# A change to a kernel

A Trainium2 kernel in raw Bass. Each change is traced through the code before it is run; then its result is given, and at the end why.

## The inputs

From the reference program:

~~~python
kernel_name = 'mk_macaron_d1_jaxref_r4_5df440'
~~~

The reference program's inputs, by name, type and shape:

~~~text
L0_attn_x: float32 [1, 4096, 256]
L0_attn_wq: float32 [256, 256]
L0_attn_bq: float32 [256]
L0_attn_wk: float32 [256, 256]
L0_attn_bk: float32 [256]
L0_attn_wv: float32 [256, 256]
L0_attn_bv: float32 [256]
L0_attn_wo: float32 [256, 256]
L0_attn_bo: float32 [256]
L0_ffn_wqkv: float32 [2, 256, 1536]
L0_ffn_q_scale: float32 [2, 64]
L0_ffn_k_scale: float32 [2, 64]
L0_ffn_wo: float32 [2, 512, 256]
L0_ffn_ln_g: float32 [2, 256]
L0_ffn_ln_b: float32 [2, 256]
L0_ffn_w1: float32 [2, 256, 1364]
L0_ffn_b1: float32 [2, 1364]
L0_ffn_w2: float32 [2, 682, 256]
L0_ffn_b2: float32 [2, 256]
~~~

## The kernel

This version passes the check below. Parts that the changes do not touch are left out, as marked.

~~~python
from collections import namedtuple
from contextlib import ExitStack
import numpy as np
import concourse.bass as bass
from concourse import mybir
F32 = mybir.dt.float32
BF16 = mybir.dt.bfloat16
ALU = mybir.AluOpType
ACT = mybir.ActivationFunctionType
AX = mybir.AxisListType
P = 128
D = 256
KC = D // P
S = 4096
NT = S // P
DEPTH = 2
WH = 8
WD = 64
# ... lines 19 to 21 left out
NH = 16
HD = D // NH
GT = 4
NG = NT // GT
GW = GT * P
# ... lines 27 to 30 left out
def tile_at(pair, before, odd, ahead=0):
    p, slot = pair + (odd + ahead) // 2, (odd + ahead) % 2
    return Tile(2 * p + slot, 2 * (p + before) + slot, slot, p + before)
def exists(pair, odd, ahead):
    return not isinstance(pair, int) or 0 <= 2 * pair + odd + ahead < NT
def pass_gate(eng, sem, semaphore, value):
    eng.wait_ge(semaphore, value)
    eng.sem_inc(sem.gates_passed, 1)
# ... lines 39 to 46 left out
def window_attention(nc, m, sem, before):
    with ExitStack() as ctx:
        def sb(name, shape, dt=F32):
            return ctx.enter_context(nc.sbuf_tensor(name + m.tag, shape, dt))
        def ps(name, shape, dt=F32):
            return ctx.enter_context(nc.psum_tensor(name + m.tag, shape, dt))
        X, h = m.X, sb("h", [P, 2, D])
# ... lines 54 to 65 left out
        scores = sb("scores", [P, WH, 2 * P])
        smax = sb("smax", [P, 2, WH])
        nbias = sb("nbias", [P, 2, WH])
        probs = sb("probs", [P, 2, WH, 2 * P])
# ... lines 70 to 83 left out
        def _(sp):
# ... lines 85 to 87 left out
            def load(pair, odd):
                a = tile_at(pair, before, odd)
                if exists(pair, odd, -2):
                    sp.wait_ge(sem.hT_made, a.count - 1)
                    sp.wait_ge(sem.rope_made, a.count - 1)
                nc.sync.dma_start(h[:, a.slot, 0:P], X[:, a.place, 0:P]).then_inc(sem.h_in[a.slot], 16)
                nc.sync.dma_start(h[1:P, a.slot, P:D], X[0:P - 1, a.place, P:D]).then_inc(sem.h_in[a.slot], 16)
                last = m.zeros[0:1, 0:P] if not exists(pair, odd, -1) else X[P - 1:P, a.place - 1, P:D]
# ... lines 96 to 99 left out
            with sp.Fori(1, NT // 2) as pair:
# ... lines 101 to 105 left out
        def _(pe):
            def step(pair, odd):
# ... lines 108 to 110 left out
                if is_cur:
                    pe.wait_ge(sem.qk_rotated, cur.count + 1)
                    for c, slot in ((0, QT), (1, KT)):
                        if is_prv:
                            pe.wait_ge(sem.masked, WH * prv.count + 4 + 2 * c)
                        for j in range(WH // 2):
                            mm = nc.tensor.transpose(ring[:, slot, j * P:(j + 1) * P], qk[:, c, j * P:(j + 1) * P], m.ident[:])
                        mm.then_inc(sem.qkT_made, 1)
                if is_nxt2:
# ... lines 120 to 122 left out
                    elif is_nxt:
                        pe.wait_ge(sem.hT_copied, nxt.count + 1)
                    for c in range(KC):
                        mm = nc.tensor.transpose(ring[:, HT, c * P:(c + 1) * P], h[:, nxt2.slot, c * P:(c + 1) * P], m.ident[:])
                    mm.then_inc(sem.hT_made, 1)
                if is_prv:
                    for n in range(4):
# ... lines 130 to 136 left out
                        for i in range(2):
                            for b in range(2):
                                mm = nc.tensor.transpose(ring[:, PT[n], (2 * i + b) * P:(2 * i + b + 1) * P],
                                                         probs[:, prv.slot, HEAD_ORDER[2 * n + i], b * P:(b + 1) * P], m.ident[:])
                        mm.then_inc(sem.pT_made, 1)
                if is_cur:
# ... lines 143 to 146 left out
                    for half in range(2):
                        if is_prv:
                            pe.wait_ge(sem.pT_copied, 4 * prv.count + 2 * half + 2)
                        for n in range(4):
                            head = 4 * half + n
                            row = WD * (head % 2)
                            mm = nc.tensor.matmul(ring[:, SC[2 * half + n % 2], (n // 2) * 2 * P:(n // 2 + 1) * 2 * P],
# ... lines 154 to 178 left out
                if is_prv:
# ... lines 180 to 182 left out
                    for j in range(INNER // P):
                        mm = nc.tensor.transpose(out_ps[:, j * P:(j + 1) * P], o[:, j * P:(j + 1) * P], m.ident[:])
# ... lines 185 to 199 left out
        def _(act):
            def step(pair, odd):
                cur, nxt, nxt2, prv = (tile_at(pair, before, odd, k) for k in (0, 1, 2, -1))
                is_cur, is_nxt, is_nxt2, is_prv = (exists(pair, odd, k) for k in (0, 1, 2, -1))
                if is_cur:
                    act.wait_ge(sem.qkT_made, 2 * cur.count + 1)
                    nc.scalar.copy(qT[:], ring[:, QT].rearrange("p (j t) -> p j t", t=P)).then_inc(sem.qkT_copied, 1)
                    act.wait_ge(sem.qkT_made, 2 * cur.count + 2)
                    nc.scalar.copy(kT[:, :, cur.slot], ring[:, KT].rearrange("p (j t) -> p j t", t=P)).then_inc(sem.qkT_copied, 1)
                if is_nxt2:
                    act.wait_ge(sem.hT_made, nxt2.count + 1)
                    nc.scalar.copy(hT[:, nxt2.slot], ring[:, HT, 0:D].rearrange("p (c t) -> p c t", t=P)).then_inc(sem.hT_copied, 1)
                if is_prv:
                    for n in range(4):
                        act.wait_ge(sem.pT_made, 4 * prv.count + n + 1)
                        a = HEAD_ORDER[2 * n]
                        nc.scalar.copy(probsT[:, a:a + 3:2], ring[:, PT[n]].rearrange("p (i b t) -> p i b t", i=2, b=2)).then_inc(sem.pT_copied, 1)
                if is_cur:
                    for n, head in enumerate(HEAD_ORDER):
                        if n % 4 == 0:
                            act.wait_ge(sem.nbias_made, 2 * cur.count + n // 4 + 1)
                        nc.scalar.activation(probs[:, cur.slot, head], scores[:, head], ACT.Exp,
# ... lines 222 to 231 left out
        def _(dve):
            def step(pair, odd):
                cur, nxt, nxt2, prv = (tile_at(pair, before, odd, k) for k in (0, 1, 2, -1))
                is_cur, is_nxt, is_nxt2, is_prv = (exists(pair, odd, k) for k in (0, 1, 2, -1))
                if is_cur:
                    mask = m.mask_first if not is_prv else m.masks[:, cur.slot]
                    for n, head in enumerate(HEAD_ORDER):
                        if n % 2 == 0:
                            pass_gate(dve, sem, sem.scores_made, 4 * cur.count + n // 2 + 1)
                        c = n % 2
                        nc.vector.tensor_tensor_reduce(out=scores[:, head], in0=ring[:, SC[n // 2], c * 2 * P:(c + 1) * 2 * P], in1=mask,
                                                       scale=1.0, scalar=-3e38, op0=ALU.add, op1=ALU.max,
# ... lines 244 to 262 left out
                if is_nxt:
# ... lines 264 to 277 left out
                    nc.vector.tensor_reduce(ssq[:, nxt.slot], squares[:].rearrange("p c (h d) -> p (c h) d", d=WD), AX.X, ALU.add).then_inc(sem.ssq_made, 1)
                if is_prv:
                    dve.wait_ge(sem.out_made, prv.count + 1)
                    nc.vector.tensor_tensor(X[:, prv.place], X[:, prv.place], out_ps[:, 0:D], ALU.add).then_inc(sem.x_added, 1)
            stepped(dve, step, -2, NT)
        @block.gpsimd
        def _(pool):
# ... lines 285 to 290 left out
            def step(pair, odd):
# ... lines 292 to 298 left out
                pass_gate(pool, sem, sem.ssq_made, nxt.count + 1)
# ... lines 300 to 304 left out
                nc.gpsimd.tensor_tensor(turned[:, 1], turned[:, 1], crossed[:, 1], ALU.add).then_inc(sem.k_turned, 1)
                nc.gpsimd.tensor_tensor(qk[:, 0], turned[:, 0], crossed[:, 0], ALU.add)
# ... lines 307 to 313 left out
def mlp(nc, m, sem, before):
    widths = [min(P, HID - c * P) for c in range(NC)]
    with ExitStack() as ctx:
        def sb(name, shape, dt=F32):
            return ctx.enter_context(nc.sbuf_tensor(name + m.tag, shape, dt))
        def ps(name, shape, dt=F32):
            return ctx.enter_context(nc.psum_tensor(name + m.tag, shape, dt))
        X, h = m.X, sb("mh", [P, GT, D])
# ... lines 322 to 326 left out
        hT = sb("mhT", [P, KC, GW])
        gate = sb("gate", [P, 2, GW])
        u = sb("u", [P, NC, GW])
        xb = sb("xb", [P, GT, D])
        turn_ps = ps("turn_ps", [P, 2, 4, P])
        ag_ps = ps("ag_ps", [P, 2, 2, GW])
        y_ps = ps("y_ps", [P, 2, 512])
        block = ctx.enter_context(nc.Block())
        def groups(eng, body):
            with eng.Fori(0, NG - 1) as g:
                body(g, before + g, True)
            body(NG - 1, before + NG - 1, False)
        @block.sync
        def _(sp):
            def load(g, count, first):
                if not first:
                    sp.wait_ge(sem.ln_applied, GT * count)
                nc.sync.dma_start(h[:, :, 0:P], X[:, bass.ds(g * GT, GT), 0:P]).then_inc(sem.mh_in, 16)
                nc.sync.dma_start(h[1:P, :, P:D], X[0:P - 1, bass.ds(g * GT, GT), P:D]).then_inc(sem.mh_in, 16)
                before_group = m.zeros[0:1, 0:P] if first else X[P - 1:P, g * GT - 1, P:D]
                nc.sync.dma_start(h[0:1, 0, P:D], before_group).then_inc(sem.mh_in, 16)
                nc.sync.dma_start(h[0:1, 1:GT, P:D], X[P - 1:P, bass.ds(g * GT, GT - 1), P:D]).then_inc(sem.mh_in, 16)
            load(0, before, True)
            with sp.Fori(1, NG) as g:
                load(g, before + g, False)
        @block.tensor
        def _(pe):
            def turn(count):
                for t in range(GT):
# ... lines 356 to 358 left out
                    for c in range(KC):
                        mm = nc.tensor.transpose(turn_ps[:, t % 2, c], hn[:, t, c * P:(c + 1) * P], m.ident[:])
# ... lines 361 to 363 left out
            def body(g, count, more):
                pe.wait_ge(sem.mhT_copied, GT * count + GT)
                for c, w in enumerate(widths):
                    if c >= 2:
                        pe.wait_ge(sem.u_made, NC * count + c - 1)
                    for half in range(2):
                        for k in range(KC):
                            mm = nc.tensor.matmul(ag_ps[0:w, c % 2, half], m.w1[:, k, half * HID + c * P:half * HID + c * P + w],
                                                  hT[:, k], start=(k == 0), stop=(k == KC - 1))
                    mm.then_inc(sem.ag_made, 1)
                if more:
# ... lines 375 to 386 left out
        def _(act):
            act.wait_ge(sem.w_mlp_in, m.w_mlp_count(before))
            def body(g, count, more):
# ... lines 390 to 396 left out
        def _(dve):
            def layernorm(count):
# ... lines 399 to 401 left out
                for t in range(GT):
                    pass_gate(dve, sem, sem.stats_made, GT * count + t + 1)
# ... lines 404 to 407 left out
            def hidden(c, w, count):
                dve.wait_ge(sem.gelu_made, NC * count + c + 1)
                nc.vector.scalar_tensor_tensor(out=u[0:w, c], in0=ag_ps[0:w, c % 2, 0], scalar=m.b1[0:w, 0, c:c + 1],
                                               in1=gate[0:w, c % 2], op0=ALU.add, op1=ALU.mult).then_inc(sem.u_made, 1)
            def copy_turned(t, count):
                dve.wait_ge(sem.mhT_made, GT * count + t + 1)
                for k in range(KC):
                    mm = nc.vector.tensor_scalar(hT[:, k, t * P:(t + 1) * P], turn_ps[:, t % 2, k],
                                                 m.ln[:, 0, k:k + 1], m.ln[:, 1, k:k + 1], ALU.mult, ALU.add)
                mm.then_inc(sem.mhT_copied, 1)
            dve.wait_ge(sem.w_mlp_in, m.w_mlp_count(before))
            layernorm(before)
            for t in range(GT):
                copy_turned(t, before)
            def body(g, count, more):
                for c, w in enumerate(widths):
                    if c == 2 and more:
                        layernorm(count + 1)
                    if c == 0 and not isinstance(count, int) or c == 0 and count > before:
                        dve.wait_ge(sem.y_made, GT * count)
                    hidden(c, w, count)
                if more:
                    for t in range(GT):
                        copy_turned(t, count + 1)
                for t in range(GT):
# ... lines 433 to 435 left out
                    nc.vector.tensor_tensor(X[:, g * GT + t], xb[:, t], y_ps[:, t % 2, 0:D], ALU.add).then_inc(sem.mx_added, 1)
            groups(dve, body)
        @block.gpsimd
        def _(pool):
            def rstds(count):
                pass_gate(pool, sem, sem.mv_made, GT * count + GT)
                nc.gpsimd.tensor_scalar(shifted_var[:], mv[:, :, 1], EPS, None, ALU.add).then_inc(sem.eps_added, 1)
# ... lines 443 to 446 left out
            def body(g, count, more):
                if not isinstance(count, int) or count > before:
                    pool.wait_ge(sem.mx_added, GT * count)
                nc.gpsimd.tensor_tensor(xb[:], X[:, bass.ds(g * GT, GT)], m.b2[:].unsqueeze(1).broadcast_to([P, GT, D]), ALU.add).then_inc(sem.xb_made, 1)
                if more:
# ... lines 452 to 455 left out
def rejoin(nc, m, sem, base, scale, store, normalise):
    X = m.X
    with ExitStack() as ctx:
        def sb(name, shape, dt=F32):
            return ctx.enter_context(nc.sbuf_tensor(name + m.tag, shape, dt))
# ... lines 461 to 469 left out
        def chunk(dram, q):
            return dram.rearrange("(t p) d -> p t d", p=P)[:, q * CT:(q + 1) * CT]
        block = ctx.enter_context(nc.Block())
        @block.sync
        def _(sp):
            for q in range(NQ if base is not None else 0):
                if scale is None:
                    nc.sync.dma_start(X[:, q * CT:(q + 1) * CT], chunk(base, q)).then_inc(base_in[q], 16)
                    continue
                if q >= 2:
                    sp.wait_ge(joined, q - 1)
                nc.sync.dma_start(part[:, q % 2], chunk(base, q)).then_inc(base_in[q], 16)
        @block.scalar
        def _(act):
            if store is not None:
                for q in range(NQ):
                    act.wait_ge(joined, q + 1)
                    nc.scalar.dma_start(chunk(store, q), X[:, q * CT:(q + 1) * CT]).then_inc(stored[q], 16)
# ... lines 488 to 490 left out
        def _(dve):
            if scale is not None:
                for q in range(NQ):
                    dve.wait_ge(base_in[q], 16)
                    x = X[:, q * CT:(q + 1) * CT].rearrange("p t d -> p (t d)")
                    nc.vector.scalar_tensor_tensor(out=x, in0=x, scalar=scale, in1=part[:, q % 2].rearrange("p t d -> p (t d)"),
                                                   op0=ALU.mult, op1=ALU.add).then_inc(joined, 1)
            if normalise:
                for q in range(NQ):
                    if scale is None and base is not None:
                        dve.wait_ge(base_in[q], 16)
                    elif scale is not None:
# ... lines 503 to 505 left out
                    for t in range(CT):
                        nc.vector.bn_stats(stats[:, t], X[:, q * CT + t]).then_inc(stats_made, 1)
# ... lines 508 to 511 left out
                    for t in range(CT):
                        nc.vector.tensor_scalar(X[:, q * CT + t], X[:, q * CT + t], mv[:, t, 0:1], rstd[:, t:t + 1],
                                                ALU.subtract, ALU.mult)
        @block.gpsimd
        def _(pool):
            if normalise:
                for q in range(NQ):
                    pool.wait_ge(mv_made, CT * (q + 1))
                    nc.gpsimd.tensor_scalar(shifted_var[:], mv[:, :, 1], EPS, None, ALU.add).then_inc(eps_added, 1)
                    pool.wait_ge(eps_added, q + 1)
                    nc.gpsimd.tensor_tensor(rstd[:], shifted_var[:], m.minus_half[:, 0:CT], ALU.pow).then_inc(rstd_made, 1)
def project_heads(nc, m, sem):
    X = m.X
    with ExitStack() as ctx:
        def sb(name, shape, dt=F32):
            return ctx.enter_context(nc.sbuf_tensor(name, shape, dt))
        def ps(name, shape, dt=F32):
            return ctx.enter_context(nc.psum_tensor(name, shape, dt))
        names = """c_w_in c_xT_made c_xT_copied qk_summed v_summed v_biased qk_biased turned_made crossed_made rot_made high_made
            rest_made mid_made parts_made partsT_made partsT_copied""".split()
# ... lines 532 to 538 left out
        tab = sb("c_tab", [P, 2, 2, 2, HD])
# ... lines 540 to 553 left out
        def _(sp):
            nc.sync.dma_start(w[:], m.cwqkv_dram).then_inc(w_in, 16)
            nc.sync.dma_start(bias[:], m.cbias_dram.partition_broadcast(P)).then_inc(w_in, 16)
            def load(pair, odd):
                a = tile_at(pair, 0, odd)
                if exists(pair, odd, -2):
                    sp.wait_ge(xT_made, a.count - 1)
                    sp.wait_ge(crossed_made, a.count - 1)
                    sp.wait_ge(turned_made, a.count - 1)
                nc.sync.dma_start(x[:, a.slot], X[:, a.place]).then_inc(tile_in[a.slot], 16)
                nc.sync.dma_start(tab[:, a.slot], m.crope_dram[a.place]).then_inc(tile_in[a.slot], 16)
            def store(pair, odd):
                a = tile_at(pair, 0, odd)
                sp.wait_ge(partsT_copied, 2 * a.count + 2)
# ... lines 568 to 571 left out
            with sp.Fori(2, NT // 2) as pair:
# ... lines 573 to 577 left out
            for slot in range(2):
                sp.wait_ge(parts_out[slot], 16 * (NT // 2))
        @block.tensor
        def _(pe):
            def step(pair, odd):
                if exists(pair, odd, 1):
# ... lines 584 to 587 left out
                    for c in range(KC):
                        mm = nc.tensor.transpose(xT_ps[:, c * P:(c + 1) * P], x[:, a.slot, c * P:(c + 1) * P], m.ident[:])
# ... lines 590 to 604 left out
                if exists(pair, odd, -2):
                    a = tile_at(pair, 0, odd, -2)
                    pe.wait_ge(parts_made, a.count + 1)
                    for qk in range(2):
                        if exists(pair, odd, -3):
                            pe.wait_ge(partsT_copied, 2 * a.count)
                        for n in range(6):
                            mm = nc.tensor.transpose(partsT_ps[:, qk, n], parts[:, a.slot, qk, n // 2, (n % 2) * P:(n % 2 + 1) * P], m.identb[:])
# ... lines 613 to 615 left out
        def _(act):
            def step(pair, odd):
                if exists(pair, odd, 1):
                    a = tile_at(pair, 0, odd, 1)
                    act.wait_ge(xT_made, a.count + 1)
                    nc.scalar.copy(xT[:, a.slot], xT_ps[:, 0:D].rearrange("p (c t) -> p c t", t=P)).then_inc(xT_copied, 1)
                if exists(pair, odd, -1):
                    a = tile_at(pair, 0, odd, -1)
                    act.wait_ge(rot_made, a.count + 1)
                    if exists(pair, odd, -3):
                        act.wait_ge(partsT_made, 2 * a.count - 2)
                    nc.scalar.copy(parts[:, a.slot, :, 0], rot[:, a.slot]).then_inc(high_made, 1)
                    act.wait_ge(rest_made, a.count + 1)
                    nc.scalar.copy(parts[:, a.slot, :, 1], rest[:, a.slot]).then_inc(mid_made, 1)
                if exists(pair, odd, -2):
                    a = tile_at(pair, 0, odd, -2)
                    if exists(pair, odd, -4):
                        act.wait_ge(parts_out[a.slot], 16 * a.turn)
                    for qk in range(2):
                        act.wait_ge(partsT_made, 2 * a.count + 1 + qk)
                        nc.scalar.copy(partsT[:, a.slot, 6 * qk:6 * qk + 6], partsT_ps[:, qk, 0:6]).then_inc(partsT_copied, 1)
            stepped(act, step, -1, NT + 1)
        @block.vector
        def _(dve):
            dve.wait_ge(w_in, 32)
            def step(pair, odd):
                if exists(pair, odd, 0):
                    a = tile_at(pair, 0, odd)
                    dve.wait_ge(qk_summed, a.count + 1)
                    if exists(pair, odd, -2):
                        dve.wait_ge(crossed_made, a.count - 1)
                    nc.vector.tensor_tensor(qkb[:, a.slot].rearrange("p c n -> p (c n)"), qk_ps[:], bias[:, 0:2 * D], ALU.add).then_inc(qk_biased, 1)
                    pass_gate(dve, sem, v_summed, a.count + 1)
                    nc.vector.tensor_tensor(m.V[:, a.place, :, 0:HD], v_ps[:, 0:D].rearrange("p (h d) -> p h d", d=HD),
                                            bias[:, 2 * D:3 * D].rearrange("p (h d) -> p h d", d=HD), ALU.add).then_inc(v_biased, 1)
                    if exists(pair, odd, -2):
                        dve.wait_ge(rot_made, a.count - 1)
                    dve.wait_ge(tile_in[a.slot], 32 * a.turn + 32)
                    dve.wait_ge(qk_biased, a.count + 1)
                    nc.vector.tensor_tensor(turned[:, a.slot].rearrange("p c (h d) -> p c h d", d=HD),
                                            qkb[:, a.slot].rearrange("p c (h d) -> p c h d", d=HD),
                                            tab[:, a.slot, :, 0].unsqueeze(2).broadcast_to([P, 2, NH, HD]), ALU.mult).then_inc(turned_made, 1)
                if exists(pair, odd, -1):
                    a = tile_at(pair, 0, odd, -1)
                    dve.wait_ge(high_made, a.count + 1)
                    nc.vector.tensor_tensor(rest[:, a.slot], rot[:, a.slot], parts[:, a.slot, :, 0], ALU.subtract).then_inc(rest_made, 1)
                    dve.wait_ge(mid_made, a.count + 1)
                    nc.vector.tensor_tensor(parts[:, a.slot, :, 2], rest[:, a.slot], parts[:, a.slot, :, 1], ALU.subtract).then_inc(parts_made, 1)
            stepped(dve, step, -1, NT + 1)
        @block.gpsimd
        def _(pool):
            nc.gpsimd.memset(m.V[:, :, :, HD:HD + 1], 1.0)
            def step(pair, odd):
                if not exists(pair, odd, 0):
                    return
                a = tile_at(pair, 0, odd)
                pool.wait_ge(tile_in[a.slot], 32 * a.turn + 32)
                pool.wait_ge(qk_biased, a.count + 1)
                if exists(pair, odd, -2):
                    pool.wait_ge(rot_made, a.count - 1)
                pairs = lambda t: t.rearrange("p c (n two) -> p c n two", two=2)
                for c in range(2):
                    for e in range(2):
                        mm = nc.gpsimd.tensor_tensor(
                            crossed[:, a.slot, c].rearrange("p (h n two) -> p h n two", two=2, h=NH)[:, :, :, e],
                            qkb[:, a.slot, c].rearrange("p (h n two) -> p h n two", two=2, h=NH)[:, :, :, 1 - e],
                            tab[:, a.slot, c, 1].rearrange("p (n two) -> p n two", two=2)[:, :, e].unsqueeze(1).broadcast_to([P, NH, HD // 2]), ALU.mult)
                mm.then_inc(crossed_made, 1)
                pool.wait_ge(crossed_made, a.count + 1)
                pool.wait_ge(turned_made, a.count + 1)
                if exists(pair, odd, -2):
                    pool.wait_ge(parts_made, a.count - 1)
                nc.gpsimd.tensor_tensor(rot[:, a.slot], turned[:, a.slot], crossed[:, a.slot], ALU.add).then_inc(rot_made, 1)
            stepped(pool, step, -1, NT + 1)
Q_PARTS = [0, 0, 0, 1, 1, 2]
K_PARTS = [0, 1, 2, 0, 1, 0]
# ... lines 692 to 719 stand in the diff
        max_parts = sb("d_max_parts", [P, 3, NT], BF16)
        maxT = sb("d_maxT", [3 * NT, P], BF16)
        st = ps("d_st", [P, 2, 2, GW])
        s_ps = ps("d_s", [P, 2, GW])
        o_ps = ps("d_o", [P, 2, 512])
        block = ctx.enter_context(nc.Block())
        def heads(eng, body):
            with eng.Fori(0, NH // 2 - 1) as pair:
                for b in range(2):
                    body(2 * pair + b, b, True)
            body(NH - 2, 0, True)
            body(NH - 1, 1, False)
        @block.sync
        def _(sp):
            def load(h, b):
                for n, part in enumerate(Q_PARTS):
                    nc.sync.dma_start(q[n * HD:(n + 1) * HD, b], m.parts_dram[part, bass.ds(h * HD, HD)]).then_inc(stack_in[b], 16)
                for n, part in enumerate(K_PARTS):
                    nc.sync.dma_start(k[n * HD:(n + 1) * HD, b], m.parts_dram[3 + part, bass.ds(h * HD, HD)]).then_inc(stack_in[b], 16)
            def max_rows(h, b):
                sp.wait_ge(maxT_copied, h + 1)
                nc.sync.dma_start(m.max_dram.rearrange("a (t c) -> (a t) c", c=P), maxT[:]).then_inc(max_row_in, 16)
                sp.wait_ge(max_row_in, 16 * h + 16)
                nc.sync.dma_start(q[SROWS:MROWS, b], m.max_dram).then_inc(max_in, 16)
            load(0, 0)
            load(1, 1)
            max_rows(0, 0)
            def body(h, b, more):
# ... lines 748 to 779 stand in the diff
                if n == 0:
                    pe.wait_ge(max_in, 16 * h + 16)
                pe.wait_ge(exp_made, FREE_ST + len(PAIRS) * h + n - 1)
                for j in range(2):
                    diagonal = j0 >= GT * g
                    mm = nc.tensor.matmul(st[:, n % 2, j, col:GW], k[0:MROWS, b, (j0 + j) * P:(j0 + j + 1) * P],
                                          q[0:MROWS, b, g * GW + col:(g + 1) * GW], start=True, stop=not diagonal)
                    if diagonal:
# ... lines 788 to 842 stand in the diff
                dve.wait_ge(max_made, 4 * h + 2)
                nc.vector.tensor_tensor(max_rest[:], neg_max[:], max_parts[:, 0], ALU.subtract).then_inc(max_made, 1)
                dve.wait_ge(max_made, 4 * h + 3)
# ... lines 846 to 891 stand in the diff
    with ExitStack() as ctx:
        def sb(name, shape, dt=F32):
            return ctx.enter_context(nc.sbuf_tensor(name, shape, dt))
        def ps(name, shape, dt=F32):
            return ctx.enter_context(nc.psum_tensor(name, shape, dt))
        names = "e_w_in recip_made o_made oT_made oT_copied y_made base_made joined".split()
        w_in, recip_made, o_made, oT_made, oT_copied, y_made, base_made, joined = (ctx.enter_context(nc.semaphore("e_" + n)) for n in names)
        mid_in, late_out = ([ctx.enter_context(nc.semaphore(f"e_{n}{i}")) for i in range(2)] for n in ("mid_in", "late_out"))
        w = sb("e_w", [P, KC, D])
        bias = sb("e_bias", [P, D])
        recip = sb("e_recip", [P, 2, NH])
        o = sb("e_o", [P, 2, D])
        oT = sb("e_oT", [P, 2, KC, P])
        mid = sb("e_mid", [P, 2, D])
        base = sb("e_base", [P, 2, D])
        late = sb("e_late", [P, 2, D])
        oT_ps = ps("e_oT_ps", [P, 2, 512])
        y_ps = ps("e_y_ps", [P, 2, 512])
        block = ctx.enter_context(nc.Block())
        @block.sync
        def _(sp):
            nc.sync.dma_start(w[:], m.cwo_dram).then_inc(w_in, 16)
            nc.sync.dma_start(bias[:], m.cbo_dram.partition_broadcast(P)).then_inc(w_in, 16)
            def load(pair, odd):
                a = tile_at(pair, 0, odd)
                if exists(pair, odd, -2):
                    sp.wait_ge(base_made, a.count - 1)
                nc.sync.dma_start(mid[:, a.slot], m.mid_dram[bass.ts(a.place, P)]).then_inc(mid_in[a.slot], 16)
            for s in range(2):
                load(s // 2, s % 2)
            with sp.Fori(1, NT // 2) as pair:
                for odd in range(2):
                    load(pair, odd)
        @block.tensor
        def _(pe):
            def step(pair, odd):
                if exists(pair, odd, 0):
                    a = tile_at(pair, 0, odd)
                    pe.wait_ge(o_made, a.count + 1)
                    if exists(pair, odd, -2):
                        pe.wait_ge(oT_copied, a.count - 1)
                    for c in range(KC):
                        mm = nc.tensor.transpose(oT_ps[:, a.slot, c * P:(c + 1) * P], o[:, a.slot, c * P:(c + 1) * P], m.ident[:])
                    mm.then_inc(oT_made, 1)
                if exists(pair, odd, -1):
                    a = tile_at(pair, 0, odd, -1)
                    pe.wait_ge(oT_copied, a.count + 1)
                    if exists(pair, odd, -3):
                        pe.wait_ge(joined, a.count - 1)
                    else:
                        pe.wait_ge(w_in, 32)
                    for c in range(KC):
                        mm = nc.tensor.matmul(y_ps[:, a.slot, 0:D], oT[:, a.slot, c], w[:, c], start=(c == 0), stop=(c == KC - 1))
                    mm.then_inc(y_made, 1)
            stepped(pe, step, 0, NT)
        @block.scalar
        def _(act):
            def step(pair, odd):
                if exists(pair, odd, 0):
                    a = tile_at(pair, 0, odd)
                    act.wait_ge(oT_made, a.count + 1)
                    if exists(pair, odd, -2):
                        act.wait_ge(y_made, a.count - 1)
                    nc.scalar.copy(oT[:, a.slot], oT_ps[:, a.slot, 0:D].rearrange("p (c t) -> p c t", t=P)).then_inc(oT_copied, 1)
                if exists(pair, odd, -1):
                    a = tile_at(pair, 0, odd, -1)
                    act.wait_ge(joined, a.count + 1)
                    nc.scalar.dma_start(m.late_dram[bass.ts(a.place, P)], late[:, a.slot]).then_inc(late_out[a.slot], 16)
            stepped(act, step, 0, NT)
            for slot in range(2):
                act.wait_ge(late_out[slot], 16 * (NT // 2))
        @block.vector
        def _(dve):
            def step(pair, odd):
                if exists(pair, odd, 0):
                    a = tile_at(pair, 0, odd)
                    nc.vector.reciprocal(recip[:, a.slot], m.O[:, a.place, :, HD]).then_inc(recip_made, 1)
                    pass_gate(dve, sem, recip_made, a.count + 1)
                    if exists(pair, odd, -2):
                        pass_gate(dve, sem, oT_made, a.count - 1)
                    nc.vector.tensor_tensor(o[:, a.slot].rearrange("p (h d) -> p h d", d=HD), m.O[:, a.place, :, 0:HD],
                                            recip[:, a.slot].unsqueeze(2).broadcast_to([P, NH, HD]), ALU.mult).then_inc(o_made, 1)
                if exists(pair, odd, -1):
# ... lines 975 to 979 left out
                    nc.vector.tensor_tensor(late[:, a.slot], base[:, a.slot], y_ps[:, a.slot, 0:D], ALU.add).then_inc(joined, 1)
                    pass_gate(dve, sem, joined, a.count + 1)
                    nc.vector.tensor_copy(X[:, a.place], late[:, a.slot])
            stepped(dve, step, 0, NT)
        @block.gpsimd
        def _(pool):
            pool.wait_ge(w_in, 32)
            def step(pair, odd):
                if exists(pair, odd, 0):
# ... lines 989 to 992 left out
                    nc.gpsimd.tensor_tensor(base[:, a.slot], mid[:, a.slot], bias[:], ALU.add).then_inc(base_made, 1)
            stepped(pool, step, 0, NT)
ATTENTION_SEMS = """h_in:2 rope_in:2 w_attn_in rope_made hT_made hT_copied qkT_made qkT_copied pT_made pT_copied
    scores_made masked nbias_made probs_made rsum_made o_summed o_made oT_made oT_copied out_made x_added
    qk_made v_made v_copied squared qk_read ssq_made ssq_kept rnorm_made k_turned qk_rotated window_cleared""".split()
MLP_SEMS = """mh_in w_mlp_in stats_made mv_made eps_added rstd_made ln_applied mhT_made mhT_copied ag_made gelu_made
    u_made y_made xb_made mx_added""".split()
# ... lines 1000 to 1008 left out
def window_tables():
    half = np.arange(0, WD, 2, dtype=np.float32)
    inv = (np.float32(1.0) / np.float32(10000.0) ** (half / np.float32(WD))).astype(np.float32)
    t = np.arange(S, dtype=np.float32)
    freqs = t[:, None] * inv[None, :]
    base = (half + np.float32(0.4 * WD)) / np.float32(1.4 * WD)
# ... lines 1015 to 1022 left out
def build(nc, a, out, stage=99):
    with ExitStack() as ctx:
        m, made = Memory(), {}
        def sb(name, shape, dt=F32):
            return ctx.enter_context(nc.sbuf_tensor(name, shape, dt))
        for name in ATTENTION_SEMS + MLP_SEMS + ["consts_in", "gates_passed"]:
            name, _, n = name.partition(":")
            each = [ctx.enter_context(nc.semaphore(name + (str(i) if n else ""))) for i in range(int(n or 1))]
            made[name] = each if n else each[0]
        sem = namedtuple("Semaphores", made)(**made)
        m.X = sb("X", [P, NT, D])
        m.ident = sb("ident", [P, P])
        m.identb = sb("identb", [P, P], BF16)
# ... lines 1036 to 1069 left out
        m.half = lambda h, b: (h - b) // 2
        m.w_mlp_count = lambda before: before * (16 * 6 // NG) + 96
        m.w_attn_count = lambda before: before * (48 // (NT // 2)) + 48
        with nc.Block() as block:
            @block.sync
            def _(sp):
                nc.sync.dma_start(m.ident[:], a["ident"]).then_inc(sem.consts_in, 16)
                nc.sync.dma_start(m.masks[:], a["masks"]).then_inc(sem.consts_in, 16)
                nc.sync.dma_start(m.identb[:], a["identb"]).then_inc(sem.consts_in, 16)
                nc.sync.dma_start(m.cmask[:], a["cmask"]).then_inc(sem.consts_in, 16)
                sp.wait_ge(sem.consts_in, 64)
            @block.gpsimd
            def _(pool):
                nc.gpsimd.memset(m.zeros[:], 0.0)
                nc.gpsimd.memset(m.minus_half[:], -0.5)
        def stack(call):
            with nc.Fori(0, DEPTH) as layer:
# ... lines 1087 to 1089 left out
                mlp(nc, m, sem, (call * DEPTH + layer) * NG)
# ... lines 1091 to 1095 left out
        with nc.sbuf_tensor("V", [P, NT, NH, HD + 1], F32) as m.V:
            project_heads(nc, m, sem)
            with nc.sbuf_tensor("O", [P, NT, NH, HD + 1], F32) as m.O:
# ... lines 1099 to 1105 left out
def causal_tables():
    dim = np.arange(HD // 2, dtype=np.float32)
    div = np.exp((np.float32(2.0) * dim / np.float32(HD) * np.float32(np.log(10000.0))).astype(np.float32)).astype(np.float32)
    theta = (np.arange(S, dtype=np.float32)[:, None] / div[None, :]).astype(np.float32).astype(np.float64)
    cos = np.repeat(np.cos(theta), 2, -1)
    sin = np.stack([-np.sin(theta), np.sin(theta)], -1).reshape(S, HD)
    both = np.stack([cos, sin], 1)
    tables = np.stack([both * HD ** -0.5, both], 1)
    return np.ascontiguousarray(tables.reshape(NT, P, 2, 2, HD).astype(np.float32))
# ... lines 1115 to 1118 left out
def arrays(i):
# ... lines 1120 to 1126 left out
    return {
# ... lines 1128 to 1132 left out
        "crope": causal_tables(), "cmask": causal_masks(), "identb": np.eye(P, dtype=mybir.dt.np(BF16)),
        "rope": window_tables(), "masks": window_masks(), "ident": np.eye(P, dtype=np.float32),
    }
def kernel(**inputs):
# ... lines 1137 to 1139 left out
    laid_out = arrays({name: np.asarray(v) for name, v in inputs.items()})
    tensors = {name: nc.dram_tensor(f"in_{name}_dram", v.shape, mybir.dt.from_np(v.dtype), kind="ExternalInput").ap()
               for name, v in laid_out.items()}
    out = nc.dram_tensor("out_dram", [S, D], F32, kind="ExternalOutput").ap()
    build(nc, tensors, out)
    result = run_bass_kernel_spmd(nc, [{f"in_{name}_dram": v for name, v in laid_out.items()}], core_ids=[0])
    return result.results[0]["out_dram"].reshape(1, S, D)
~~~

## The check

Each version is built for the chip and then run in the instruction-level simulator with its race detector on. The run must end, and the outputs must be finite and agree with the reference within bounds. A version can fail by a data race, a semaphore race, a deadlock, NaN or inf, wrong values, a read of memory that it has not written, or a refusal by the build. The simulator fills memory that was never written with NaN and refuses most reads of bytes that still belong to an earlier tile.

## Change 1, to the kernel above

~~~diff
--- before.py
+++ after.py
@@ -692,28 +692,46 @@
 SROWS = len(Q_PARTS) * HD
 MROWS = SROWS + 3
 PAIRS = [(g, j) for g in range(NG) for j in range(0, GT * (g + 1), 2)]
+NQUAD = len(PAIRS) // 2
+GROUP_END = {(g + 1) * (g + 2) // 2 - 1: g for g in range(NG)}
 CHUNKS = [(t, c) for t in range(NT) for c in range(t // GT + 1)]
-LEAD, TRAIL = 5, 5
-FILL = [[] for _ in PAIRS]
-for _i in range(len(CHUNKS)):
-    FILL[LEAD + _i * (len(PAIRS) - LEAD - TRAIL) // len(CHUNKS)].append(_i)
-TURN = len(PAIRS) - 3
+LEAD, TRAIL = 3, 7
+def quad_items():
+    items = [[] for _ in range(NQUAD)]
+    for i in range(len(CHUNKS)):
+        items[LEAD + i * (NQUAD - LEAD - TRAIL) // len(CHUNKS)].append(("chunk", i))
+    items[NQUAD - TRAIL + 1].append(("maxima", 0))
+    for quad, g in GROUP_END.items():
+        if g < NG - 1:
+            items[quad + 1].append(("sums", g))
+    return items
+ITEMS = quad_items()
+FIRST_ITEMS = [("chunk", i) for i in range(len(CHUNKS))] + [("maxima", 0)]
+HEAD_ITEMS = [item for quad in ITEMS for item in quad] + [("sums", NG - 1)]
+LAST_ITEMS = [item for item in HEAD_ITEMS if item[0] == "sums"]
 FREE_ST, FREE_PROBS, FREE_O = 2, 4, 2
-S_ITEMS = len(CHUNKS) + 1
+def item_count(h, item, more):
+    if isinstance(h, int) and h < 0:
+        return FIRST_ITEMS.index(item)
+    return len(FIRST_ITEMS) + len(HEAD_ITEMS) * h + (HEAD_ITEMS if more else LAST_ITEMS).index(item)
+def item_slot(h, b, item, more):
+    return item_count(h if isinstance(h, int) and h < 0 else b, item, more) % 2
 def causal_attention(nc, m, sem):
     with ExitStack() as ctx:
         def sb(name, shape, dt=F32):
             return ctx.enter_context(nc.sbuf_tensor(name, shape, dt))
         def ps(name, shape, dt=F32):
             return ctx.enter_context(nc.psum_tensor(name, shape, dt))
-        names = "s_made s_read st_made exp_made pv_done o_read v_in max_made split_made maxT_copied max_in max_row_in rows_set".split()
-        (s_made, s_read, st_made, exp_made, pv_done, o_read, v_in, max_made, split_made, maxT_copied, max_in, max_row_in,
+        names = "s_made s_read st_made exp_made pv_done o_read v_cleared v_in max_made split_made maxT_copied max_in max_row_in rows_set".split()
+        (s_made, s_read, st_made, exp_made, pv_done, o_read, v_cleared, v_in, max_made, split_made, maxT_copied, max_in, max_row_in,
          rows_set) = (ctx.enter_context(nc.semaphore("d_" + n)) for n in names)
         stack_in = [ctx.enter_context(nc.semaphore(f"d_stack_in{i}")) for i in range(2)]
         q = sb("d_q", [P, 2, S], BF16)
         k = sb("d_k", [P, 2, S], BF16)
         probs = sb("d_probs", [P, 4, 2, GW])
-        vh = sb("d_v", [P, 2, NT, HD + 1])
+        vh = sb("d_v", [P, 2, NT, 32])
+        no_v = sb("d_no_v", [P, 32], BF16)
+        sums = sb("d_sums", [P, 2, GW])
         chunk_max = sb("d_chunk_max", [P, NT, NG])
         neg_max = sb("d_neg_max", [P, NT])
         max_rest = sb("d_max_rest", [P, NT])
@@ -748,32 +766,38 @@
                 if more:
                     max_rows(h + 1, 1 - b)
                 if more and not (isinstance(h, int) and h + 2 >= NH):
-                    sp.wait_ge(pv_done, FREE_PROBS + len(PAIRS) * (h + 1))
+                    sp.wait_ge(exp_made, FREE_ST + len(PAIRS) * (h + 1))
                     load(h + 2, b)
             heads(sp, body)
         @block.tensor
         def _(pe):
-            def chunk(h, b, i):
+            def chunk(h, b, i, slot):
                 t, c = CHUNKS[i]
                 w = min(GW, (t + 1) * P - c * GW)
-                n = S_ITEMS * b + i
-                slot = n % 2
                 if i == 0:
-                    pe.wait_ge(stack_in[b], 192 * (h // 2 if isinstance(h, int) else m.half(h, b)) + 192)
-                if not (isinstance(h, int) and h == 0 and i < 2):
-                    pe.wait_ge(s_read, S_ITEMS * h + i - 1)
+                    pe.wait_ge(stack_in[b], 192 * ((h - b) // 2) + 192)
                 last = c == t // GT
                 mm = nc.tensor.matmul(s_ps[:, slot, 0:w], q[0:SROWS, b, t * P:(t + 1) * P], k[0:SROWS, b, c * GW:c * GW + w],
                                       start=True, stop=not last)
                 if last:
                     mm = nc.tensor.matmul(s_ps[:, slot, w - P:w], m.identb[:], m.cmask[:, 2], start=False, stop=True)
                 mm.then_inc(s_made, 1)
-            def turn_maxima(h, b):
-                slot = (S_ITEMS * b + len(CHUNKS)) % 2
-                pe.wait_ge(s_read, S_ITEMS * h + len(CHUNKS) - 1)
-                pe.wait_ge(split_made, h + 1)
-                nc.tensor.transpose(s_ps[0:3 * NT, slot, 0:P // 2].bitcast(BF16), max_parts[:].rearrange("p a t -> p (a t)"),
-                                    m.identb[:]).then_inc(s_made, 1)
+            def item(h, b, which, more):
+                n, slot = item_count(h, which, more), item_slot(h, b, which, more)
+                if not (isinstance(n, int) and n < 2):
+                    pe.wait_ge(s_read, n - 1)
+                kind, i = which
+                if kind == "chunk":
+                    chunk(h + 1, 1 - b, i, slot)
+                elif kind == "maxima":
+                    pe.wait_ge(split_made, h + 2)
+                    nc.tensor.transpose(s_ps[0:3 * NT, slot, 0:P // 2].bitcast(BF16), max_parts[:].rearrange("p a t -> p (a t)"),
+                                        m.identb[:]).then_inc(s_made, 1)
+                else:
+                    pe.wait_ge(o_read, FREE_O + NG * h + i + 1)
+                    for t in range(GT):
+                        mm = nc.tensor.transpose(s_ps[:, slot, t * P:(t + 1) * P], sums[:, i % 2, t * P:(t + 1) * P], m.ident[:])
+                    mm.then_inc(s_made, 1)
             def scores(h, b, n):
                 g, j0 = PAIRS[n]
                 col = P * max(0, j0 - GT * g)
@@ -788,55 +812,66 @@
                         mm = nc.tensor.matmul(st[:, n % 2, j, col:col + P * (j + 1)], m.identb[:],
                                               m.cmask[:, 1 - j:2].rearrange("p a i -> p (a i)"), start=False, stop=True)
                 mm.then_inc(st_made, 1)
-            def sum_values(h, b, n):
-                g, j0 = PAIRS[n]
-                pe.wait_ge(exp_made, FREE_ST + len(PAIRS) * h + n + 1)
-                if n == 0:
+            def sum_values(h, b, quad):
+                g, j0 = PAIRS[2 * quad]
+                pe.wait_ge(exp_made, FREE_ST + len(PAIRS) * h + 2 * quad + 2)
+                if quad == 0:
                     pe.wait_ge(v_in, h + 1)
                 if j0 == 0:
                     pe.wait_ge(o_read, FREE_O + NG * h + g - 1)
-                for j in range(j0, j0 + 2):
-                    for t in range(max(j, GT * g), GT * (g + 1)):
-                        i = t % GT
-                        mm = nc.tensor.matmul(o_ps[:, g % 2, i * (HD + 1):(i + 1) * (HD + 1)], probs[:, n % 4, j - j0, i * P:(i + 1) * P],
-                                              vh[:, b, j], start=(j == 0 and i == 0), stop=(j == t), skip_group_check=True)
-                mm.then_inc(pv_done, 1)
+                if g == 0:
+                    for c in range(4):
+                        nc.tensor.matmul(o_ps[32 * c:32 * c + 32, g % 2], no_v[0:SROWS], k[0:SROWS, b, 0:GW],
+                                         start=True, stop=False, skip_group_check=True)
+                for c in range(4):
+                    col = P * c if j0 == GT * g else 0
+                    mm = nc.tensor.matmul(o_ps[32 * c:32 * c + 32, g % 2, col:GW], vh[:, b, j0 + c],
+                                          probs[:, (2 * quad + c // 2) % 4, c % 2, col:GW],
+                                          start=(j0 == 0 and g > 0), stop=(j0 == GT * g), skip_group_check=True)
+                mm.then_inc(pv_done, 2)
             pe.sem_inc(pv_done, FREE_PROBS)
-            pe.wait_ge(rows_set, 2)
-            for i in range(len(CHUNKS)):
-                chunk(0, 0, i)
-            turn_maxima(0, 0)
+            pe.wait_ge(rows_set, 3)
+            for which in FIRST_ITEMS:
+                item(-1, 1, which, True)
+            for n in range(2):
+                scores(0, 0, n)
             def body(h, b, more):
-                scores(h, b, 0)
-                for n in range(len(PAIRS)):
-                    if n + 1 < len(PAIRS):
-                        scores(h, b, n + 1)
-                    if more:
-                        for i in FILL[n]:
-                            chunk(h + 1, 1 - b, i)
-                        if n == TURN:
-                            turn_maxima(h + 1, 1 - b)
-                    sum_values(h, b, n)
+                for quad in range(NQUAD):
+                    items = [i for i in ITEMS[quad] if more or i[0] == "sums"]
+                    third = -(-len(items) // 3)
+                    for which in items[:third]:
+                        item(h, b, which, more)
+                    for j in range(2):
+                        if quad + 1 < NQUAD:
+                            scores(h, b, 2 * quad + 2 + j)
+                        elif more:
+                            scores(h + 1, 1 - b, j)
+                        for which in items[third * (j + 1):third * (j + 2)]:
+                            item(h, b, which, more)
+                    sum_values(h, b, quad)
+                item(h, b, ("sums", NG - 1), more)
             heads(pe, body)
         @block.scalar
         def _(act):
             act.sem_inc(exp_made, FREE_ST)
+            act.sem_inc(o_read, FREE_O)
+            def copy_sums(h, g):
+                quad = (g + 1) * (g + 2) // 2 - 1
+                act.wait_ge(pv_done, FREE_PROBS + len(PAIRS) * h + 2 * quad + 2)
+                nc.scalar.copy(sums[:, g % 2], o_ps[:, g % 2]).then_inc(o_read, 1)
             def body(h, b, more):
                 for n, (g, j0) in enumerate(PAIRS):
                     col = P * max(0, j0 - GT * g)
                     act.wait_ge(st_made, len(PAIRS) * h + n + 1)
                     act.wait_ge(pv_done, FREE_PROBS + len(PAIRS) * h + n - 3)
                     nc.scalar.activation(probs[:, n % 4, :, col:GW], st[:, n % 2, :, col:GW], ACT.Exp).then_inc(exp_made, 1)
+                    if n % 2 and n // 2 - 1 in GROUP_END:
+                        copy_sums(h, GROUP_END[n // 2 - 1])
+                copy_sums(h, NG - 1)
             heads(act, body)
         @block.vector
         def _(dve):
-            def chunk_maxima(h, b, i):
-                t, c = CHUNKS[i]
-                w = min(GW, (t + 1) * P - c * GW)
-                dve.wait_ge(s_made, S_ITEMS * h + i + 1)
-                nc.vector.tensor_reduce(chunk_max[:, t, c:c + 1], s_ps[:, (S_ITEMS * b + i) % 2, 0:w], AX.X, ALU.max).then_inc(s_read, 1)
             def split_maxima(h):
-                dve.wait_ge(s_read, S_ITEMS * h + len(CHUNKS))
                 nc.vector.tensor_reduce(neg_max[:], chunk_max[:], AX.X, ALU.max, negate=True).then_inc(max_made, 1)
                 dve.wait_ge(max_made, 4 * h + 1)
                 nc.vector.tensor_copy(max_parts[:, 0], neg_max[:]).then_inc(max_made, 1)
@@ -846,46 +881,48 @@
                 nc.vector.tensor_copy(max_parts[:, 1], max_rest[:]).then_inc(max_made, 1)
                 dve.wait_ge(max_made, 4 * h + 4)
                 nc.vector.tensor_tensor(max_parts[:, 2], max_rest[:], max_parts[:, 1], ALU.subtract).then_inc(split_made, 1)
-            def copy_turned(h, b):
-                dve.wait_ge(s_made, S_ITEMS * h + S_ITEMS)
-                slot = (S_ITEMS * b + len(CHUNKS)) % 2
-                if not (isinstance(h, int) and h == 0):
-                    dve.wait_ge(max_row_in, 16 * h)
-                nc.vector.tensor_copy(maxT[:], s_ps[0:3 * NT, slot, 0:P // 2].bitcast(BF16)).then_inc(s_read, 1)
-                dve.wait_ge(s_read, S_ITEMS * h + S_ITEMS)
-                dve.sem_inc(maxT_copied, 1)
-            def read_sums(h, g):
-                pass_gate(dve, sem, pv_done, FREE_PROBS + len(PAIRS) * h + PAIRS.index((g, GT * (g + 1) - 2)) + 1)
-                nc.vector.tensor_copy(m.O[:, GT * g:GT * (g + 1), h], o_ps[:, g % 2, 0:GT * (HD + 1)].rearrange("p (t d) -> p t d", t=GT)).then_inc(o_read, 1)
-            dve.sem_inc(o_read, FREE_O)
+            def item(h, b, which, more):
+                n, slot = item_count(h, which, more), item_slot(h, b, which, more)
+                kind, i = which
+                if kind == "chunk":
+                    t, c = CHUNKS[i]
+                    w = min(GW, (t + 1) * P - c * GW)
+                    dve.wait_ge(s_made, n + 1)
+                    nc.vector.tensor_reduce(chunk_max[:, t, c:c + 1], s_ps[:, slot, 0:w], AX.X, ALU.max).then_inc(s_read, 1)
+                    if i == len(CHUNKS) - 1:
+                        dve.wait_ge(s_read, n + 1)
+                        split_maxima(h + 1)
+                elif kind == "maxima":
+                    dve.wait_ge(s_made, n + 1)
+                    if not (isinstance(h, int) and h < 0):
+                        dve.wait_ge(max_row_in, 16 * (h + 1))
+                    nc.vector.tensor_copy(maxT[:], s_ps[0:3 * NT, slot, 0:P // 2].bitcast(BF16)).then_inc(s_read, 1)
+                    dve.wait_ge(s_read, n + 1)
+                    dve.sem_inc(maxT_copied, 1)
+                else:
+                    pass_gate(dve, sem, s_made, n + 1)
+                    nc.vector.tensor_reduce(m.O[:, GT * i:GT * (i + 1), h],
+                                            s_ps[:, slot].rearrange("p (t c d) -> p t d c", t=GT, c=4)[:, :, 0:HD + 1],
+                                            AX.X, ALU.add).then_inc(s_read, 1)
             nc.vector.memset(k[SROWS:MROWS], 1.0).then_inc(rows_set, 1)
+            nc.vector.memset(no_v[:], 0.0).then_inc(rows_set, 1)
             nc.vector.memset(chunk_max[:], -3e38).then_inc(rows_set, 1)
-            dve.wait_ge(rows_set, 2)
-            for i in range(len(CHUNKS)):
-                chunk_maxima(0, 0, i)
-            split_maxima(0)
-            copy_turned(0, 0)
+            dve.wait_ge(rows_set, 3)
+            for which in FIRST_ITEMS:
+                item(-1, 1, which, True)
             def body(h, b, more):
-                for n in range(len(PAIRS)):
-                    if more:
-                        for i in FILL[n]:
-                            chunk_maxima(h + 1, 1 - b, i)
-                        if FILL[n] and FILL[n][-1] == len(CHUNKS) - 1:
-                            split_maxima(h + 1)
-                        if n == TURN:
-                            copy_turned(h + 1, 1 - b)
-                    g, j0 = PAIRS[n - 1]
-                    if n and j0 == GT * (g + 1) - 2:
-                        read_sums(h, g)
-                read_sums(h, NG - 1)
+                for which in HEAD_ITEMS if more else LAST_ITEMS:
+                    item(h, b, which, more)
             heads(dve, body)
         @block.gpsimd
         def _(pool):
-            nc.gpsimd.tensor_copy(vh[:, 0], m.V[:, :, 0]).then_inc(v_in, 1)
+            nc.gpsimd.memset(vh[:], 0.0).then_inc(v_cleared, 1)
+            pool.wait_ge(v_cleared, 1)
+            nc.gpsimd.tensor_copy(vh[:, 0, :, 0:HD + 1], m.V[:, :, 0]).then_inc(v_in, 1)
             def body(h, b, more):
                 if more:
                     pass_gate(pool, sem, pv_done, FREE_PROBS + len(PAIRS) * h)
-                    nc.gpsimd.tensor_copy(vh[:, 1 - b], m.V[:, :, h + 1]).then_inc(v_in, 1)
+                    nc.gpsimd.tensor_copy(vh[:, 1 - b, :, 0:HD + 1], m.V[:, :, h + 1]).then_inc(v_in, 1)
             heads(pool, body)
 def project_out(nc, m, sem):
     X = m.X
~~~

### Trace

**Step 1. The diff, hunk by hunk.**
- Constants: FILL and TURN become ITEMS per quad (two pairs). `item_count` numbers uses of `s_ps`, and `item_slot` gives the bank.
- Allocations: `vh` grows to 32 columns. `no_v`, `sums` and semaphore `v_cleared` are new.
- SP: `load(h + 2, b)` waits on `exp_made` instead of `pv_done`.
- PE: `chunk`, a maxima turn and new "sums" transposes share `s_ps`. `sum_values` writes transposed sums to `o_ps` in four 32-partition strips. `pv_done` rises by 2. The next head's first two scores are issued early.
- ACT: `copy_sums` moves `o_ps` to `sums` and owns `o_read`.
- DVE: `item` replaces three helpers; `m.O` is written by a reduce over four strips; `rows_set` reaches 3.
- Pool: clears `vh`, then copies 17 columns.

**Step 2. Tables.** NT=32, GT=4, NG=8, so PAIRS has 2·36=72 entries and NQUAD=36. GROUP_END keys are 0, 2, 5, 9, 14, 20, 27, 35. CHUNKS has 144. Chunks land in quads 3 to 28 (143·26//144=25, plus 3), maxima in quad 30, sums 0 to 6 in quads 1, 3, 6, 10, 15, 21, 28. FIRST_ITEMS has 145, HEAD_ITEMS 153, LAST_ITEMS 8. Every index is in range.

**Step 3. Does the PE issue items in HEAD_ITEMS order?** With `third = -(-len(items) // 3)`, the slices [:third], [third:2third], [2third:3third] cover the list in order, and ("sums", 7) closes each head. DVE walks the same list. For h=15, both use LAST_ITEMS. Bank: `item_slot` uses b for h; 153 is odd and h has b's parity, so (145+153h+i)%2 equals (145+153b+i)%2. Item n waits `s_read` ≥ n-1, meaning item n-2 in that bank was read; DVE waits `s_made` ≥ n+1. n=0 and 1 skip the wait only for h=-1. Counts join: the last first item is 144, head 0 starts at 145.

**Step 4. `sum_values` operands and coverage.** Quad 0: g=0, j0=0. For c=0..3 stationary `vh[:, 0, c]` is [128,32], moving `probs[:, c//2, c%2, 128c:512]`, output `o_ps[32c:32c+32, 0, 128c:512]`. Pair 1 was exponentiated from column 256, and c=2, 3 read from 256 and 384, so nothing unwritten is read. Could columns below 128c stay unwritten? The `no_v` matmuls with `start=True` write all 512 columns of each strip first. For g>0, the j0=0 quad is off the diagonal with `start=True` over 512 columns. Does one strip's start clear another's bits? The Trainium skill's PSUM page makes the zero region bank × written quadrants, so the strips are independent. Strip starts 0/32/64/96 are legal column tiles by the TensorE page. Row starts are all 0, so no two row tiles share a bank. The `no_v` operands are both bf16 over 96 rows, and `k[0:96]` was loaded before the chunk's `stack_in` wait, so zero times finite is zero.

**Step 5. `probs` reuse.** Exp n waits `pv_done` ≥ 4+72h+n-3. n=4 (quad 2) needs 4+72h+1, met by +2, quad 0 done: the reader of slot 0. n=5 needs +2, likewise. n=0 of the next head needs 72h+1, met at 72h+2, quad 34 of the previous head, which read slots 0 and 1. PE waits `exp_made` ≥ 2+72h+2q+2, both pairs of the quad. The increment of 2 sits on one engine instruction. The overview lists compute increments as 1, yet the programming model gives 1 as permitted, and `sem_inc(..., 4)` is a sequencer operation that proves nothing here; a small refusal risk remains.

**Step 6. `o_ps` and `sums`.** `copy_sums(h, g)` waits `pv_done` ≥ 4+72h+2·end+2, exactly the group's last quad. It gives `o_read` 2+8h+g+1. PE begins group g at `o_read` ≥ 2+8h+g-1, the copy of g-2; for g=0 the copy of group 6 of the previous head, same bank. The transposes wait `o_read` ≥ 2+8h+g+1. Is `sums[:, g%2]` overwritten while group g-2 is transposed? Those transposes stand in quad end(g-2)+1, before that quad's values, and matmuls complete in program order, so `pv_done` for end(g) covers them. Group 7's transposes end head h and precede quad 2 of the next head, whose count gates group 1.

**Step 7. Cycles.** ACT copies group 0 after exp 3 (n//2-1=0). PE's sums 0 in quad 1 waits for that; scores 2 and 3 were issued in quad 0, and exps 2, 3 need `pv_done` at most 4+72h. It proceeds. At quad 35, `scores(h+1, 1-b, 0)` waits `max_in` 16(h+1)+16: maxima were turned at quad 30, DVE copies, SP sends, and SP's earlier load waited only for head h-1's exps. It also waits exp 70 of head h, which needs quad 33. `scores(.., 1)` waits exp 71. Then quad 35's values run, ACT copies group 7, PE turns it. No cycle.

**Step 8. SP's changed wait.** `exp_made` ≥ 2+72(h+1) means all head-h exps ended, so all head-h score matmuls did. Remaining readers of `q`, `k` slot b: head h's chunks (head h-1) and the `no_v` matmuls in quad 0, all earlier on PE than pair 71. `vh` is not loaded here. `q[96:99]` for h+1 is written after `maxT_copied`, after the maxima of quad 30, later than head h-1's scores. `chunk(h+1, 1-b)` computes (h+1-(1-b))//2 = pair+b, giving 192·(pair+b)+192, correct for its load.

**Step 9. DVE.** Last chunk waits `s_read` ≥ n+1, then `split_maxima(h+1)`: `max_made` 4(h+1)+1 and on, `split_made` h+2, what PE awaits. Maxima waits `max_row_in` 16(h+1), so `maxT` is free. The sums reduce sees [P,4,17,4] from (t c d) and writes `m.O[:, 4i:4i+4, h]` as [P,4,17]; one PSUM input, SBUF output. Columns 17 to 31 are left out. Values: strip c holds keys j≡c mod 4, and the four are added.

**Step 10. Pool, first writes, space.** `vh` memset, `v_cleared`, copies: columns 17 to 31 are zero before `v_in` rises. The copy to slot 1-b awaits `pv_done` 4+72h, all quads of head h-1. `no_v` is set before `rows_set` 3, which PE awaits. Growth is 3840+4096+64=8000 bytes per partition; X, V, O, q, k, probs and the other shown tiles come to about 162 KiB, but the weights held in `m` are left out, so the total against about 208 KiB cannot be formed. PSUM is 4+2+2 banks, unchanged.

**Step 11. Weighing.** No ordering, count or value fault was found. The riskiest new access is the ACT overwrite of `sums`, closed by `act.wait_ge(pv_done, FREE_PROBS + len(PAIRS) * h + 2 * quad + 2)` with PE's in-order completion. What remains is a build refusal over space or the increment of 2. The forecast is a pass.

Verdict before the run: it passes the check (chance of passing: 82 in 100).

### Result

The version passed the check.

## Why change 1 passed

A near version read memory that it had not written, or went out of bounds:

~~~text
RuntimeError: Attempt to read data for psum tensor d_o (id: 13) accessed memory that's potentially conflicting with
  - ring_s0 (line 52, 
~~~

From that version to this one:

~~~diff
--- before.py
+++ after.py
@@ -731,4 +731,5 @@
         probs = sb("d_probs", [P, 4, 2, GW])
         vh = sb("d_v", [P, 2, NT, 32])
+        no_v = sb("d_no_v", [P, 32], BF16)
         sums = sb("d_sums", [P, 2, GW])
         chunk_max = sb("d_chunk_max", [P, NT, NG])
@@ -819,12 +820,16 @@
                 if j0 == 0:
                     pe.wait_ge(o_read, FREE_O + NG * h + g - 1)
+                if g == 0:
+                    for c in range(4):
+                        nc.tensor.matmul(o_ps[32 * c:32 * c + 32, g % 2], no_v[0:SROWS], k[0:SROWS, b, 0:GW],
+                                         start=True, stop=False, skip_group_check=True)
                 for c in range(4):
                     col = P * c if j0 == GT * g else 0
                     mm = nc.tensor.matmul(o_ps[32 * c:32 * c + 32, g % 2, col:GW], vh[:, b, j0 + c],
                                           probs[:, (2 * quad + c // 2) % 4, c % 2, col:GW],
-                                          start=(j0 == 0), stop=(j0 == GT * g), skip_group_check=True)
+                                          start=(j0 == 0 and g > 0), stop=(j0 == GT * g), skip_group_check=True)
                 mm.then_inc(pv_done, 2)
             pe.sem_inc(pv_done, FREE_PROBS)
-            pe.wait_ge(rows_set, 2)
+            pe.wait_ge(rows_set, 3)
             for which in FIRST_ITEMS:
                 item(-1, 1, which, True)
@@ -901,6 +906,7 @@
                                             AX.X, ALU.add).then_inc(s_read, 1)
             nc.vector.memset(k[SROWS:MROWS], 1.0).then_inc(rows_set, 1)
+            nc.vector.memset(no_v[:], 0.0).then_inc(rows_set, 1)
             nc.vector.memset(chunk_max[:], -3e38).then_inc(rows_set, 1)
-            dve.wait_ge(rows_set, 2)
+            dve.wait_ge(rows_set, 3)
             for which in FIRST_ITEMS:
                 item(-1, 1, which, True)
~~~

The weak place is group 0, where quad 0 is also the diagonal quad. There `col = P * c`, so strip c's value matmul writes columns 128c to 511 only: strips 1, 2 and 3 leave 128, 256 and 384 columns below. Yet `nc.scalar.copy(sums[:, g % 2], o_ps[:, g % 2])` reads all 128 partitions and 512 columns, and the DVE reduce adds all four strips.

The version keeps this right by first running four `no_v` matmuls with `start=True` over all 512 columns of each strip, then `start=(j0 == 0 and g > 0)` so that the values accumulate on zeros. The PSUM page supports this: a start clears bits per bank and written quadrant, and each strip is one quadrant. `no_v` is zeroed before PE passes `rows_set` 3.

The near version had no `no_v` and used `start=(j0 == 0)`. Its message is a read of `d_o` touching bytes that belong to the earlier `ring_s0`; the reading instruction is not printed, and is likely `copy_sums(0, 0)`. The checker's rule against reading an earlier tile's bytes decides that run. In later heads the same columns would hold the previous head's group 6 sums, since a start clears bits and not data; that would add wrong finite values (not run). Groups above 0 open with an off-diagonal quad over all 512 columns.

On a chip. No chip run of this version is shown, and a pass in the simulator leaves that open.

The trace in hindsight. The forecast was right. Step 4 decided it: it asked whether "columns below 128c stay unwritten" and closed that with the `no_v` matmuls and the per-quadrant zero region; the near run bears out the need for the `no_v` matmuls. 

Step 11 named the `sums` overwrite as the riskiest access; the near version shows that the full-bank read of `o_ps` in group 0 was at least as exposed.

Two doubts are settled for the build and simulator only: `then_inc(pv_done, 2)` is accepted, and the space suffices. Step 10 gave only a partial sum and said that the total could not be formed, because the weights held in `m` are left out.

To carry over. When a causal accumulation into PSUM is split into partition strips, compare the columns that each strip writes in the group whose first block is diagonal with the columns that the evacuating copy reads, and find the write that covers the difference.
